# A change to a kernel

A Trainium2 kernel in Tile for eight cores. Each change is traced through the code before it is run; then its result is given, and at the end why.

## The inputs

From the reference program:

~~~python
kernel_name = 'mk_audio_tower_d1_tok_audfeat512_r4_7a1646'
~~~

The reference program's inputs, by name, type and shape, before any split over the cores:

~~~text
x: bfloat16 [16, 750, 64]
L0_tok_kernel: bfloat16 [9, 64, 128]
L0_tok_bias: bfloat16 [128]
L0_attn_Wqkv: bfloat16 [128, 384]
L0_attn_bqkv: bfloat16 [384]
L0_attn_Wout: bfloat16 [128, 128]
L0_attn_bout: bfloat16 [128]
L0_attn_ln_gamma: bfloat16 [128]
L0_attn_ln_beta: bfloat16 [128]
L0_attn_decay_logits: bfloat16 [8]
L0_ffn_W_router: bfloat16 [128, 32]
L0_ffn_b_router: bfloat16 [32]
L0_ffn_W_up: bfloat16 [8, 128, 341]
L0_ffn_b_up: bfloat16 [8, 341]
L0_ffn_W_down: bfloat16 [32, 341, 128]
L0_ffn_b_down: bfloat16 [32, 128]
~~~

## The kernel

This version passes the check below. Parts that the changes do not touch are left out, as marked.

~~~python
import numpy as np
import concourse.bass as bass
import concourse.tile as tile
from concourse import mybir
from concourse.kernels.custom_comms import mesh
from concourse.libnrt import PhysicalAddress, get_dma_mask_from_physical, logical_to_physical_core_id
F32 = mybir.dt.float32
F16 = mybir.dt.float16
BF = mybir.dt.bfloat16
I32 = mybir.dt.int32
U32 = mybir.dt.uint32
ALU = mybir.AluOpType
ACT = mybir.ActivationFunctionType
AX = mybir.AxisListType
GROUPS = [list(range(8))]
NT = 12
TOPK = 371
NROW = 11872
RND = 8
NARM = 512
ORDER = (
    "1110540215412011004001242143214525041212410411013420420111032000210120201220222100302211110010120012"
    "0010223210312212031021103133001121133052123333330232300221030131301113333332031131322123303133332000"
    "231232020102210321313320223313200030332231322302003233233"
)
NA = (3, 3)
LAM_HALF = 1.0 / (1.0 + 1e-7)
FCH = ((0, 114), (114, 114), (228, 113))
def input_shard_spec():
    full = ("core_a", "core_b", "hbm")
    return {
        "x": (full, None, None),
        "L0_ffn_W_up": (full, None, None),
        "L0_ffn_b_up": (full, None),
        "L0_ffn_W_down": (full, None, None),
        "L0_ffn_b_down": (full, None),
    }
class InOrder:
    def __init__(self, tc, eng):
        self.tc, self.eng = tc, eng
    def __getattr__(self, name):
        f = getattr(self.eng, name)
        def call(*a, **k):
            return self.tc.keep_in_program_order(f(*a, **k))
        return call
def bcast_rows(ap, n):
    return ap.partition_broadcast(n)
def kernel(tc: tile.TileContext, ins: dict, outs: list) -> None:
    nc = tc.nc
    V, S, G, T, Y = nc.vector, nc.scalar, nc.gpsimd, nc.tensor, nc.sync
    out = outs[0]
    import ml_dtypes
    eye = np.eye(128, dtype=np.float32)
    pp = np.arange(128)
    band = np.zeros((128, 4, 128), np.float32)
    for t in range(128):
        for k in range(9):
            for b, off in ((0, 0), (1, 110)):
                r = t + k + off
                band[r % 128, 2 * b + r // 128 if r < 256 else 0, t] = 1.0
    band3 = np.zeros((128, 1, 128), np.float32)
    for t in range(128):
        for k in range(9):
# ... lines 64 to 66 left out
    for t in range(128):
        for k in range(9):
            r = t + k + 110
            if r >= 256:
                band[r % 128, 0, t] = 1.0 if (t <= r % 128 <= t + 8) else 0.0
    band = np.concatenate([band, band3], axis=1)
    cols = {}
    def pack(parts, dt):
        w = sum(v.shape[1] for v in parts.values())
        arr = np.zeros((128, w), np.float32)
        o = 0
        for k_, v in parts.items():
            arr[:, o : o + v.shape[1]] = v
            cols[k_] = (o, o + v.shape[1])
            o += v.shape[1]
        return arr.astype(dt)
    slot3 = np.arange(3)[None, :] * 128 + pp[:, None]
    ke = (pp // 16) % 4
    kk = pp // 64
    offs_np = np.concatenate(
        [(2 * np.arange(4)[None, :] + kk[:, None] + 1) * 8.0 ** -(r_ + 1) for r_ in range(RND)], axis=1
    )
    one = np.ones((128, 1))
    hm = (pp[:, None] // 16 == np.arange(8)[None, :]).astype(np.float32)
    cf32 = pack(
        {
            "eye32": eye,
            "pcol": pp[:, None],
            "vm1": np.where(pp[:, None] >= 102, -1.0, 0.0),
            "islot1": slot3 + 1,
            "keep3": slot3 < TOPK,
            "junk3": np.where(slot3 < TOPK, 0, NROW + pp[:, None]),
            "offs": offs_np,
            "esel": (ke[:, None] == np.arange(4)[None, :]) * (pp[:, None] % 16 == 0) * (kk[:, None] == 0),
            "parity": (pp[:, None] // 16 % 2 == np.arange(2)[None, :]),
            "blkm32": np.repeat(hm, 17, axis=1),
            "cutc": one * (TOPK - 0.5 - np.array([[0, 0, 0, 0, 1024, 1024, 1024, 1024]])),
        },
        np.float32,
    )
    carry_np = np.ones((1, 4, 96))
    carry_np[:, :, 0] = 0
    cf16 = pack(
        {
            "eye16": eye,
            "causal": pp[:, None] <= pp[None, :],
            "su16": pp[:, None] < pp[None, :],
            "iota384": one * np.arange(384)[None, :],
            "iota_c": one * np.arange(96)[None, :],
            "zero96": np.zeros((128, 96)),
        },
        np.float16,
    )
    same = ke[:, None] == ke[None, :]
    cbf = pack(
        {
            "sel0": same * (kk[:, None] == 0),
            "sel1": same * (kk[:, None] == 1),
            "nsel0": -0.5 * same * (kk[:, None] == 0),
            "nsel1": -0.5 * same * (kk[:, None] == 1),
            "negm": np.where(pp[:, None] <= pp[None, :], 0.0, -1e30),
        },
        ml_dtypes.bfloat16,
    )
    band_d = nc.inline_tensor(band.reshape(128, 640).astype(ml_dtypes.bfloat16), name="band_d")
    cf32_d = nc.inline_tensor(cf32, name="cf32_d")
    cf16_d = nc.inline_tensor(cf16, name="cf16_d")
    eyeb_d = nc.inline_tensor(eye.astype(ml_dtypes.bfloat16), name="eyeb_d")
    cbf_d = nc.inline_tensor(cbf, name="cbf_d")
    tab_d = nc.dram_tensor("tab_d", [128 * 96, 128], F16)
    ytab_d = nc.dram_tensor("ytab_d", [NROW + 128, 128], BF)
    h2_d = nc.dram_tensor("h2_d", [1484, 128], F16)
    import contextlib
    with contextlib.ExitStack() as es:
        es.enter_context(nc.allow_low_precision(reason="counts below 256 are exact in bfloat16"))
        cp = es.enter_context(tc.sbuf_pool(name="consts", bufs=1))
        wk = es.enter_context(tc.sbuf_pool(name="work", bufs=2))
        C32 = cp.tile([128, cf32.shape[1]], F32, name="C32")
        C16 = cp.tile([128, cf16.shape[1]], F16, name="C16")
        CB = cp.tile([128, cbf.shape[1]], BF, name="CB")
        def cst(t, k_):
            return t[:, cols[k_][0] : cols[k_][1]]
        eye16, causal, su16, iota384, iota_c, zero96 = (
            cst(C16, k_) for k_ in ("eye16", "causal", "su16", "iota384", "iota_c", "zero96")
        )
        sel0, sel1, nsel0, nsel1, negm = (cst(CB, k_) for k_ in ("sel0", "sel1", "nsel0", "nsel1", "negm"))
        eye32, pcol, vm1, islot1, keep3, junk3, offs, esel, parity, blkm32, cutc = (
            cst(C32, k_)
            for k_ in ("eye32", "pcol", "vm1", "islot1", "keep3", "junk3", "offs", "esel", "parity", "blkm32", "cutc")
        )
        with tc.psum_pool(name="psum1", bufs=8) as pp1:
            def ps(shape, dt=F32):
                return pp1.tile(shape, dt, name="ps", tag="ps")
            def bc_mid(ap, n):
                return ap.unsqueeze(1).to_broadcast([ap.shape[0], n, ap.shape[1]])
            def bc_last(ap, n):
                return ap.unsqueeze(len(ap.shape)).to_broadcast(list(ap.shape) + [n])
            x = ins["x"]
            x2 = cp.tile([128, 12, 128], BF, name="x2")
            V.memset(x2[64:128, 11, :], 0.0)
            xt = x[:, :, :].flatten().tensor
            eyeb = cp.tile([128, 128], BF, name="eyeb")
            Y.dma_start(out=x2[:, 0:6, :], in_=bass.AP(xt, 0, [[64, 128], [8192, 6], [1, 128]]))
# ... lines 170 to 173 left out
            Wc = cp.tile([128, 5, 128], BF, name="Wc")
            kf = ins["L0_tok_kernel"][:, :, :].rearrange("k c f -> (k c) f")
            V.memset(Wc[64:128, 4, :], 0.0)
            lgb = cp.tile([128, 1], BF, name="lgb")
            bandt = cp.tile([128, 5, 128], BF, name="bandt")
# ... lines 179 to 182 left out
            btok = cp.tile([128, 128], BF, name="btok")
            G.dma_start(out=btok[:], in_=bcast_rows(ins["L0_tok_bias"][:], 128))
            Y.dma_start(out=C16[:], in_=cf16_d[:, :])
            Wqkv = cp.tile([128, 384], BF, name="Wqkv")
            Y.dma_start(out=Wqkv[:], in_=ins["L0_attn_Wqkv"][:, :])
            brow = cp.tile([2, 384], BF, name="brow")
            V.memset(brow[:, 0:256], 1.0)
            V.memset(brow[:, 256:384], 0.0)
            G.dma_start(out=brow[0:1, :], in_=ins["L0_attn_bqkv"][:].unsqueeze(0))
            one1 = cp.tile([128, 1], F32, name="one1")
            V.memset(one1[:], 1.0)
            neg1 = cp.tile([128, 1], F32, name="neg1")
            V.memset(neg1[:], -1.0)
            inv128 = cp.tile([128, 128], BF, name="inv128")
            V.memset(inv128[:], 1.0 / 128)
            ninv = cp.tile([2, 128], BF, name="ninv")
            V.memset(ninv[:], -1.0 / 128)
            Wz = cp.tile([128, 384], F16, name="Wz")
            Y.dma_start(out=C32[:], in_=cf32_d[:, :])
            Y.dma_start(out=CB[:], in_=cbf_d[:, :])
            Wob = cp.tile([128, 128], BF, name="Wob")
            Y.dma_start(out=Wob[:], in_=ins["L0_attn_Wout"][:, :])
            bob = cp.tile([1, 128], BF, name="bob")
            Y.dma_start(out=bob[:], in_=ins["L0_attn_bout"][:].unsqueeze(0))
            gam = cp.tile([128, 128], BF, name="gam")
            bet = cp.tile([128, 128], BF, name="bet")
            Y.dma_start(out=gam[:], in_=bcast_rows(ins["L0_attn_ln_gamma"][:], 128))
            Y.dma_start(out=bet[:], in_=bcast_rows(ins["L0_attn_ln_beta"][:], 128))
            Wr = cp.tile([128, 32], BF, name="Wr")
            Y.dma_start(out=Wr[:], in_=ins["L0_ffn_W_router"][:, :])
            brz = cp.tile([128, 32], BF, name="brz")
            V.memset(brz[:], 0.0)
            Y.dma_start(out=brz[0:1, :], in_=ins["L0_ffn_b_router"][:].unsqueeze(0))
            onesb = cp.tile([128, 128], BF, name="onesb")
            V.memset(onesb[:], 1.0)
            ones16 = cp.tile([128, 128], F16, name="ones16")
            V.memset(ones16[:], 1.0)
            ones128 = cp.tile([128, 128], F32, name="ones128")
            G.memset(ones128[:], 1.0)
            half = cp.tile([128, 12], F32, name="half")
            nhalf = cp.tile([128, 3], F32, name="nhalf")
            V.memset(half[:], 0.5)
            V.memset(nhalf[:], -0.5)
            bup16 = cp.tile([114, 3], BF, name="bup16")
            V.memset(bup16[:], 0.0)
            zero = cp.tile([128, 1500], BF, name="zero")
            V.memset(zero[:], 0.0)
            aT = cp.tile([114, 4, 3, 384], F16, name="aT")
            V.memset(aT[:, :, 2, :], 1.0)
            bout = cp.tile([128, 128], F16, name="bout")
            V.memset(bout[:], 0.0)
            rs2 = cp.tile([128, 2, 13], BF, name="rs2")
            V.memset(rs2[:, :, 12:13], 0.0)
            vx = cp.tile([128, NT, 8, 17], F16, name="vx")
            G.memset(vx[:, :, :, 16], 1.0 / 64)
            V, S, G, T = (InOrder(tc, e) for e in (V, S, G, T))
            lam = cp.tile([128, 1], F32, name="lam")
            iexp = cp.tile([128, 9], F32, name="iexp")
            pw = cp.tile([128, 9], F32, name="pw")
            qk32 = cp.tile([128, 2, 128], F32, name="qk32")
            qd = cp.tile([128, 128], F16, name="qd")
            kdp = cp.tile([128, 2, 128], F16, name="kdp")
            l128 = pw[:, 8:9]
            Wout = cp.tile([128, 128], F16, name="Wout")
            Wog = cp.tile([128, 128], F16, name="Wog")
            bog = cp.tile([128, 128], F16, name="bog")
            for n, v in enumerate((-63.0, 1.0, 2.0, 4.0, 8.0, 16.0, 32.0, 64.0, 128.0)):
                nc.vector.memset(iexp[:, n : n + 1], v)
            def s_prep(g, d):
                S.activation(lam[:], lgb[:], ACT.Exp, scale=-1.0)
                V.tensor_scalar(lam[:], lam[:], 1.0, None, ALU.add)
                V.reciprocal(lam[:], lam[:])
                yield
                G.tensor_tensor(pw[:], lam[:].to_broadcast([128, 9]), iexp[:], op=ALU.pow)
                yield
                V.tensor_copy(qk32[:, 0, 0:1], pw[:, 0:1])
                for n in range(7):
                    yield
                    w = 1 << n
                    V.tensor_scalar(qk32[:, 0, w : 2 * w], qk32[:, 0, 0:w], pw[:, 1 + n : 2 + n], None, ALU.mult)
                yield
                S.copy(qd[:], qk32[:, 0, :])
                V.reciprocal(qk32[:, 1, :], qk32[:, 0, :])
                for a in range(2):
                    V.tensor_scalar(kdp[:, a, :], qk32[:, 1, :], parity[:, a : a + 1], None, ALU.mult)
            def s_wz(g, d):
                p = ps([128, 384])
                T.matmul(p[:], inv128[:], Wqkv[:], start=True, stop=False)
                T.matmul(p[:], ninv[:], brow[:], start=False, stop=True)
                yield
                V.tensor_tensor(Wz[:], Wqkv[:], p[:], ALU.subtract)
            def s_wout(g, d):
                for src, dst, n in ((Wob, Wout, 128), (bob, bout, 1)):
                    m = wk.tile([n, 1], F32, name="wmean")
                    j = wk.tile([n, 128], F16, name="wjunk")
                    S.activation(j[:], src[:], ACT.Copy, scale=-1.0 / 128, accum_out=m[:])
                    yield
                    S.activation(dst[0:n, :], src[:], ACT.Identity, bias=m[:])
                G.tensor_tensor(Wog[:], Wout[:], gam[:], op=ALU.mult)
                G.tensor_tensor(bog[:], bout[:], gam[:], op=ALU.mult)
            xsq = cp.tile([128, 12, 64], BF, name="xsq")
            rsq = cp.tile([128, 12], F32, name="rsq")
            for a in range(2):
                sl = slice(6 * a, 6 * a + 6)
                V.tensor_tensor(xsq[:, sl, :], x2[:, sl, 0:64], x2[:, sl, 0:64], ALU.mult)
                V.tensor_reduce(rsq[:, sl], xsq[:, sl, :], AX.X, ALU.add)
            V.tensor_copy(rs2[:, 0, 0:12], rsq[:])
            V.tensor_tensor(rs2[:, 1, 0:12], rsq[:], rs2[:, 0, 0:12], ALU.subtract)
            x2T = cp.tile([128, 1536], BF, name="x2T")
            for hh in range(2):
                p = ps([128, 768], BF)
                for j in range(6):
                    T.transpose(p[:, 128 * j : 128 * j + 128], x2[:, 6 * hh + j, :], eyeb[:])
                S.copy(x2T[:, 768 * hh : 768 * hh + 768], p[:])
            wps = ps([128, 12])
            for o0, cuts in ((0, ((0, 0), (1, 1))), (6, ((2, 5), (3, 6), (4, 7)))):
                seq = [(w, c, u) for w, c in cuts for u in range(2)]
                for n, (w, c, u) in enumerate(seq):
                    T.matmul(wps[:, o0 : o0 + 6], bandt[:, w, :], rs2[:, u, c : c + 6], start=n == 0, stop=n == len(seq) - 1)
            wsq = cp.tile([128, 12], F32, name="wsq")
            V.tensor_scalar(wsq[:], wps[:], 0.0, None, ALU.max)
            scl = cp.tile([128, 12], F32, name="scl")
            GT = ((0, 3), (6, 9), (3, 6), (9, 12))
            L = {}
            def late():
                Wup = cp.tile([128, 341], BF, name="Wup")
                Y.dma_start(out=Wup[:], in_=ins["L0_ffn_W_up"][0, :, :])
                bup = cp.tile([114, 3], F32, name="bup")
                for j, (f0, fn) in enumerate(FCH):
                    Y.dma_start(out=bup16[0:fn, j : j + 1], in_=ins["L0_ffn_b_up"][0, f0 : f0 + fn].unsqueeze(1))
                Wd = cp.tile([114, 3, 4, 128], BF, name="Wd")
                for j, (f0, fn) in enumerate(FCH):
                    Y.dma_start(out=Wd[0:fn, j, :, :], in_=ins["L0_ffn_W_down"][:, f0 : f0 + fn, :].rearrange("e f h -> f e h"))
                Y.dma_start(out=Wd[113:114, 2, :, :], in_=ins["L0_ffn_b_down"][:, :].unsqueeze(0))
                Y.dma_start(out=ytab_d[:, :].flatten().rearrange("(p q e) -> p q e", p=128, q=8), in_=zero[:].unsqueeze(1).to_broadcast([128, 8, 1500]))
                L["allo"] = []
                for k, n in enumerate((256, 324, 324, 324, 256)):
                    t = cp.tile([128, 8, n], BF, name="allo_%d" % k)
                    L["allo"].append(t)
                L.update(Wup=Wup, bup=bup, Wd=Wd, aT=aT)
            h = cp.tile([128, NT, 128], F16, name="h")
            z = cp.tile([128, NT, 128], F16, name="z")
            zT = cp.tile([128, NT, 128], F16, name="zT")
            qT = cp.tile([128, NT, 128], F16, name="qT")
            kT = cp.tile([128, 2, NT, 128], F16, name="kT")
            ktok = cp.tile([128, NT, 128], F16, name="ktok")
            A = cp.tile([128, NT, 136], F16, name="A")
            o16 = cp.tile([128, NT, 128], F16, name="o16")
            hb = cp.tile([128, NT, 128], F16, name="hb")
            h2 = cp.tile([128, NT, 128], F16, name="h2")
            xf = cp.tile([128, NT, 128], F16, name="xf")
            Pg = cp.tile([128, 32, NT], F32, name="Pg")
            st = [dict() for _ in GT]
            def stats(g, d, src, name):
                mv = d["mv"] = wk.tile([128, 3, 2], F32, name=name, bufs=4)
                b6 = wk.tile([128, 3, 6], F32, name="b6", bufs=8)
                for i in range(3):
                    V.bn_stats(b6[:, i, :], src[:, GT[g][0] + i, :])
                yield
                for i in range(3):
                    V.bn_aggr(mv[:, i, :], b6[:, i, :])
                yield
                d["r"] = rstd(mv[:, :, 1])
            def rstd(var):
                r = wk.tile([128, 3], F32, name="rstd", bufs=8)
                G.tensor_scalar(r[:], var, 1e-5, None, ALU.add)
                G.tensor_tensor(r[:], r[:], nhalf[:], op=ALU.pow)
                return r
            def s_conv(g, d):
                p = d["p"] = ps([128, 3, 128])
                for i in range(3):
                    t = GT[g][0] + i
                    o = 750 * (t // 6) + 128 * (t % 6)
                    for j in range(5):
                        T.matmul(p[:, i, :], x2T[:, o + 2 * j : o + 2 * j + 128], Wc[:, j, :], start=(j == 0), stop=(j == 4))
            def s_scl(g, d):
                t0, t1 = GT[g]
                if g != 3:
# ... lines 361 to 366 left out
                    yield
                    V.tensor_scalar(sc, sc, 1e-7, None, ALU.add)
                    V.reciprocal(sc, sc)
                    V.tensor_scalar(sc, sc, 1.0, LAM_HALF, ALU.min, ALU.mult)
            def s_tanh(g, d):
                for i in range(3):
                    t = GT[g][0] + i
                    S.activation(h[:, t, :], d["p"][:, i, :], ACT.Tanh, scale=scl[:, t : t + 1])
            def s_relu(g, d):
                hs = h[:, GT[g][0] : GT[g][1], :]
                V.tensor_tensor(hs, hs, bc_mid(btok[:], 3), ALU.add)
                V.tensor_scalar(hs, hs, 0.0, None, ALU.max)
                yield
                yield from stats(g, d, h, "mv1")
            def s_z(g, d):
                for i in range(3):
                    t = GT[g][0] + i
                    V.tensor_scalar(z[:, t, :], h[:, t, :], d["mv"][:, i, 0:1], d["r"][:, i : i + 1], ALU.subtract, ALU.mult)
            def tr3(g, src, dst, bias=None):
                p = ps([128, 3, 128], F16)
                for i in range(3):
                    T.transpose(p[:, i, :], src[:, GT[g][0] + i, :], eye16)
                yield
                if bias is None:
                    S.copy(dst, p[:])
                else:
                    S.activation(dst, p[:], ACT.Identity, bias=bias)
            def s_zt(g, d):
                yield from tr3(g, z, zT[:, GT[g][0] : GT[g][1], :], one1[:])
            def s_qkv(g, d):
                sl = slice(*GT[g])
                d["pqk"] = []
                for w in range(2):
                    p = ps([128, 3, 128])
                    T.matmul(p[:], Wz[:, 128 * w : 128 * w + 128], zT[:, sl, :], start=True, stop=True)
                    d["pqk"].append(p)
                    yield
                p = d["pv"] = ps([128, 3, 128])
                for i in range(3):
                    T.matmul(p[:, i, :], zT[:, GT[g][0] + i, :], Wz[:, 256:384], start=True, stop=True)
            def s_elu(g, d):
                sl = slice(*GT[g])
                u = {}
                for w in (1, 0):
                    e = wk.tile([128, 3, 128], F16, name="e", bufs=8)
# ... lines 412 to 423 left out
            def s_ktok(g, d):
                p = ps([128, 3, 128])
                for i in range(3):
                    t = GT[g][0] + i
                    for a in range(2):
                        T.matmul(p[:, i, :], kT[:, a, t, :], eye16, start=(a == 0), stop=(a == 1))
                yield
                S.copy(ktok[:, GT[g][0] : GT[g][1], :], p[:])
# ... lines 432 to 444 left out
            def s_score(a):
                def f(g, d):
                    sT = d["sT%d" % a] = wk.tile([128, 4, 3, 128], F16, name="sT", bufs=8)
# ... lines 448 to 465 left out
            def s_out(g, d):
                po = d["po"] = ps([128, 3, 8, 17])
                for i in range(3):
                    t = GT[g][0] + i
                    for hh in range(8):
                        sT = d["sT%d" % (hh % 2)]
                        if t % 6:
                            T.matmul(po[:, i, hh, :], qT[:, t, :], A[:, t, 17 * hh : 17 * hh + 17], start=True, stop=False)
                        T.matmul(po[:, i, hh, :], sT[:, hh // 2, i, :], vx[:, t, hh, :], start=not t % 6, stop=True)
                    yield
            def s_norm(g, d):
                po = d["po"]
                den = wk.tile([128, 3, 8], F32, name="den", bufs=4)
                V.tensor_scalar(den[:], po[:, :, :, 16], 1e-5 * 4 / 64, None, ALU.add)
                V.reciprocal(den[:], den[:])
                V.tensor_tensor(
                    o16[:, GT[g][0] : GT[g][1], :].rearrange("p i (h e) -> p i h e", h=8), po[:, :, :, 0:16], bc_last(den[:], 16), ALU.mult
                )
            def s_proj(g, d):
                oT = wk.tile([128, 3, 128], F16, name="oT", bufs=4)
                yield from tr3(g, o16, oT[:])
                yield
                for key, w, b in (("pp", Wout, bout), ("pg", Wog, bog)):
                    p = d[key] = ps([128, 3, 128])
                    T.matmul(p[:], ones16[:], bc_mid(b[:], 3), start=True, stop=False)
                    for i in range(3):
                        T.matmul(p[:, i, :], oT[:, i, :], w[:], start=False, stop=(i == 2))
                    yield
            def s_ln2(g, d):
                var = wk.tile([128, 3], F32, name="var2", bufs=4)
                for i in range(3):
                    j = wk.tile([128, 128], F16, name="sqj", bufs=4)
                    S.activation(j[:], d["pp"][:, i, :], ACT.Square, scale=128.0**-0.5, accum_out=var[:, i : i + 1])
                yield
                d["r"] = rstd(var[:])
            def s_h2(g, d):
                sl = slice(*GT[g])
                for i in range(3):
                    t = GT[g][0] + i
                    V.scalar_tensor_tensor(h2[:, t, :], d["pg"][:, i, :], d["r"][:, i : i + 1], hb[:, t, :], ALU.mult, ALU.add)
                yield
                yield from stats(g, d, h2, "mv3")
# ... lines 508 to 513 left out
            def s_xf(g, d):
                for i in range(3):
                    t = GT[g][0] + i
                    V.tensor_scalar(xf[:, t, :], h2[:, t, :], d["mv"][:, i, 0:1], d["r"][:, i : i + 1], ALU.subtract, ALU.mult)
            def s_router(g, d):
                xfT = wk.tile([128, 3, 128], F16, name="xfT", bufs=4)
                yield from tr3(g, xf, xfT[:])
                yield
                p = d["pl"] = ps([128, 3, 32])
                T.matmul(p[:], onesb[:], bc_mid(brz[:], 3), start=True, stop=False)
                for i in range(3):
                    T.matmul(p[:, i, :], xfT[:, i, :], Wr[:], start=False, stop=(i == 2))
            def s_soft(g, d):
                lg = wk.tile([128, 3, 32], F32, name="lg", bufs=4)
                mx = wk.tile([128, 3], F32, name="mx", bufs=4)
                V.tensor_reduce(mx[:], d["pl"][:], AX.X, ALU.max)
                V.tensor_tensor(lg[:], d["pl"][:], bc_last(mx[:], 32), ALU.subtract)
                yield
                S.activation(lg[:], lg[:], ACT.Exp)
                d["lg"], d["mx"] = lg, mx
            def s_prob(g, d):
                lg, mx = d["lg"], d["mx"]
                V.tensor_reduce(mx[:], lg[:], AX.X, ALU.add)
                V.reciprocal(mx[:], mx[:])
                V.tensor_tensor(Pg[:, :, GT[g][0] : GT[g][1]].rearrange("p g i -> p i g"), lg[:], bc_last(mx[:], 32), ALU.mult)
                if g >= 2:
                    i = GT[g][1] - 1
                    V.tensor_scalar(Pg[96:128, :, i], Pg[96:128, :, i], vm1[96:128, :], None, ALU.add)
            stages = [s_scl, s_conv, s_tanh, s_relu, s_z, s_zt, s_qkv, s_elu, s_ktok, s_score(0), s_state, s_score(1),
                      s_out, s_norm, s_proj, s_ln2, s_h2, s_xf, s_router, s_soft, s_prob]
            V, S, G, T = nc.vector, nc.scalar, nc.gpsimd, nc.tensor
            late()
            def chain(fs, g, d):
                for f in fs:
                    r = f(g, d)
                    if r is not None:
                        yield from r
                    yield
            streams = [chain(stages, g, st[g]) for g in range(4)]
            streams += [chain([s_prep], 0, {}), chain([s_wz, s_wout], 0, {})]
            V, S, G, T = (InOrder(tc, e) for e in (V, S, G, T))
            for c in ORDER:
                next(streams[int(c)], None)
            S.copy(L["bup"][:], bup16[:])
            V, S, G, T = nc.vector, nc.scalar, nc.gpsimd, nc.tensor
            h2f = cp.tile([128, 1484], F16, name="h2f")
            Y.dma_start(out=h2f[:], in_=h2_d[:, :].flatten().rearrange("(p e) -> p e", p=128))
        pp_ = es.enter_context(tc.psum_pool(name="psum", bufs=4))
        pp2 = es.enter_context(tc.psum_pool(name="psum2", bufs=2))
        def ps(shape, dt=F32):
            return pp_.tile(shape, dt, name="ps", tag="ps")
        allo = L["allo"]
        Wup, bup, Wd, aT = L["Wup"], L["bup"], L["Wd"], L["aT"]
        PT = cp.tile([128, 8, 4, NT], F32, name="PT")
        mesh.tile_mesh_alltoall_device(
# ... lines 569 to 583 left out
        PE_ = cp.tile([128, 4, 8, NT], F32, name="PE_")
        CC = cp.tile([128, 2, 4, 16], F32, name="CC")
        rest = cp.tile([128, 4, 96], F32, name="rest")
        V.tensor_copy(PE_[:].rearrange("p e r i -> p r e i"), PT[:])
        PEv = PE_[:].rearrange("p e r i -> p e (r i)")
        for e in range(4):
            V.max(out=CC[:, 0, e, 0:8], in_=PEv[:, e, :])
        for e in range(4):
            V.match_replace(out=rest[:, e, :], in_to_replace=CC[:, 0, e, 0:8], in_values=PEv[:, e, :], imm_value=-1.0)
        for e in range(4):
            V.max(out=CC[:, 0, e, 8:16], in_=rest[:, e, :])
        V.tensor_copy(CC[:, 1, :, :], CC[:, 0, :, :])
        pE = ps([128, 128])
        T.transpose(pE[:], CC[:].rearrange("p k e j -> p (k e j)"), eye32)
        ET = cp.tile([128, 128], F32, name="ET")
        S.copy(ET[:], pE[:])
        base = wk.tile([128, 1], F32, name="base")
        V.memset(base[:], 0.0)
        thr = wk.tile([128, 4], F32, name="thr")
        V.tensor_copy(thr[:], offs[:, 0:4])
        for rd in range(RND):
            cnt = wk.tile([128, 2], BF, name="cnt")
            sgn = wk.tile([128, 2], BF, name="sgn")
            for q in range(2):
                junk = wk.tile([128, 128], BF, name="junk", bufs=4)
                S.activation(junk[:], ET[:], ACT.Sign, bias=thr[:, 2 + q : 3 + q], scale=-1.0, accum_out=sgn[:, q : q + 1])
                junk = wk.tile([128, 128], BF, name="junk", bufs=4)
                V.tensor_scalar(junk[:], ET[:], thr[:, q : q + 1], None, ALU.is_ge, ALU.add, accum_out=cnt[:, q : q + 1])
            p = ps([128, 8])
            T.matmul(p[:, 0:2], sel0, cnt[:], start=True, stop=True)
            T.matmul(p[:, 2:4], sel1, cnt[:], start=True, stop=True)
            T.matmul(p[:, 4:6], nsel0, sgn[:], start=True, stop=True)
            T.matmul(p[:, 6:8], nsel1, sgn[:], start=True, stop=True)
            if rd < RND - 1:
                ob = wk.tile([128, 4], F32, name="ob")
                V.tensor_scalar(ob[:], offs[:, 4 * rd + 4 : 4 * rd + 8], base[:], None, ALU.add)
            acc = wk.tile([128, 1], F32, name="acc")
            j8 = wk.tile([128, 8], F32, name="j8")
            step = 8.0 ** -(rd + 1)
            V.scalar_tensor_tensor(j8[:], p[:], 0.0, cutc, ALU.add, ALU.is_ge, accum_out=acc[:])
            if rd < RND - 1:
                thr = wk.tile([128, 4], F32, name="thr")
                V.scalar_tensor_tensor(thr[:], acc[:].to_broadcast([128, 4]), step, ob[:], ALU.mult, ALU.add)
            base2 = wk.tile([128, 1], F32, name="base")
            V.scalar_tensor_tensor(base2[:], acc[:], step, base[:], ALU.mult, ALU.add)
            base = base2
        S.activation(sgn[:, 0:1], sgn[:, 1:2], ACT.Silu)
        be = wk.tile([128, 4], F32, name="be")
        V.tensor_scalar(be[:], esel, base[:], None, ALU.mult)
        pth = ps([128, 4])
        T.matmul(pth[:], ones128[:], be[:], start=True, stop=True)
        th4 = cp.tile([128, 4], F32, name="th4")
        V.tensor_copy(th4[:], pth[:])
        sel = cp.tile([128, 4, 96], F16, name="sel")
        cum = cp.tile([128, 4, 96], F16, name="cum")
        end = cp.tile([128, 4], F32, name="end")
        fld = cp.tile([128, 4, 194], F16, name="fld")
        S.copy(fld[:, :, 96:192], PEv)
        V.tensor_copy(fld[:, :, 193], pcol.to_broadcast([128, 4]))
        c3 = cp.tile([128, 4, 3], F32, name="c3")
        w3 = cp.tile([128, 4, 3], F32, name="w3")
        p3 = cp.tile([128, 4, 3], F32, name="p3")
        gidx = cp.tile([128, 4, 3], U32, name="gidx")
        yidx = cp.tile([128, 4, 3], U32, name="yidx")
        Xg = cp.tile([128, 4, 3, 128], F16, name="Xg")
        eo = cp.tile([128, 4, 3, 128], BF, name="eo")
        hold = {}
        def pick(e):
            V.tensor_scalar(sel[:, e, :], PEv[:, e, :], th4[:, e : e + 1], None, ALU.is_ge)
            V.tensor_tensor_scan(cum[:, e, :], sel[:, e, :], zero96, 0.0, ALU.add, ALU.add)
            pof = ps([128, 1])
            T.matmul(pof[:], su16, cum[:, e, 95:96], start=True, stop=True)
            V.tensor_tensor(fld[:, e, 0:96], cum[:, e, :], sel[:, e, :], ALU.mult)
            V.tensor_copy(fld[:, e, 192:193], pof[:])
            V.tensor_tensor(end[:, e : e + 1], pof[:], cum[:, e, 95:96], ALU.add)
            oh0 = wk.tile([128, 384], F16, name="oh0")
            V.tensor_scalar(oh0[:], iota384, fld[:, e, 192:193], None, ALU.is_ge)
            oh = wk.tile([128, 384], F16, name="oh")
            V.scalar_tensor_tensor(oh[:], iota384, end[:, e : e + 1], oh0[:], ALU.is_lt, ALU.mult)
            pr = pp2.tile([128, 3, 256], F32, name="pr", tag="pr")
            for j in range(3):
                T.matmul(pr[:, j, 0:194], oh[:, 128 * j : 128 * j + 128], fld[:, e, :], start=True, stop=True)
            js = wk.tile([128, 3], F32, name="js")
            V.scalar_tensor_tensor(js[:], islot1, 0.0, pr[:, :, 192], ALU.add, ALU.subtract)
            mt = wk.tile([128, 3, 96], F16, name="mt", bufs=4)
            V.tensor_tensor(mt[:], pr[:, :, 0:96], bc_last(js[:], 96), ALU.is_equal)
            mc = wk.tile([128, 3, 96], F16, name="mc")
            V.tensor_tensor(mc[:], mt[:], bc_mid(iota_c, 3), ALU.mult)
            V.tensor_reduce(c3[:, e, :], mc[:], AX.X, ALU.add)
            V.scalar_tensor_tensor(gidx[:, e, :], pr[:, :, 193], 96.0, c3[:, e, :], ALU.mult, ALU.add)
            V.tensor_copy(p3[:, e, :], pr[:, :, 193])
            mw = hold[e] = wk.tile([128, 3, 96], F16, name="mw", bufs=4)
            V.tensor_tensor(mw[:], pr[:, :, 96:192], mt[:], ALU.mult)
        def gather(e):
            for j in range(3):
                tc.keep_in_program_order(
                    G.indirect_dma_start(
                        out=Xg[:, e, j, :],
                        out_offset=None,
                        in_=tab_d[:, :],
                        in_offset=bass.IndirectOffsetOnAxis(ap=gidx[:, e, j : j + 1], axis=0),
                    )
                )
        def weigh(e):
            mw = hold[e]
            V.tensor_reduce(w3[:, e, :], mw[:], AX.X, ALU.add)
            qi = wk.tile([128, 3], I32, name="qi")
            qf = wk.tile([128, 3], F32, name="qf")
            yx = wk.tile([128, 3], F32, name="yx")
            V.tensor_scalar(qi[:], c3[:, e, :], -2.5, 1.0 / 6, ALU.add, ALU.mult)
            V.scalar_tensor_tensor(yx[:], c3[:, e, :], 128.0, p3[:, e, :], ALU.mult, ALU.add)
            V.tensor_copy(qf[:], qi[:])
            V.scalar_tensor_tensor(yx[:], qf[:], -26.0, yx[:], ALU.mult, ALU.add)
            V.tensor_tensor(yx[:], yx[:], keep3, ALU.mult)
            V.tensor_tensor(yidx[:, e, :], yx[:], junk3, ALU.add)
        scattered = [[] for _ in range(4)]
        acc_of = {}
        xg_of = {}
        def load(e, i):
            pt = ps([128, 128], F16)
            T.transpose(pt[:], Xg[:, e, i, :], eye16)
            xgT = wk.tile([128, 128], F16, name="xgT", bufs=4)
            S.copy(xgT[:], pt[:])
            xg_of[e, i] = xgT
        def up(e, i):
            xgT = xg_of[e, i]
            p = acc_of[e, i] = ps([128, 4, 128])
            for j, (f0, fn) in enumerate(FCH):
                T.matmul(p[0:fn, j, :], Wup[:, f0 : f0 + fn], xgT[:], start=True, stop=True)
            for j, (f0, fn) in enumerate(FCH):
                S.activation(aT[0:fn, e, j, 128 * i : 128 * i + 128], p[0:fn, j, :], ACT.Silu, bias=bup[0:fn, j : j + 1])
        def down(e, i):
            p = acc_of[e, i]
            for j in range(3):
                T.matmul(p[:, 3, :], aT[:, e, j, 128 * i : 128 * i + 128], Wd[:, j, e, :], start=(j == 0), stop=(j == 2))
            S.activation(eo[:, e, i, :], p[:, 3, :], ACT.Copy, scale=w3[:, e, i : i + 1])
            d = tc.keep_in_program_order(
                G.indirect_dma_start(
                    out=ytab_d[:, :],
                    out_offset=bass.IndirectOffsetOnAxis(ap=yidx[:, e, i : i + 1], axis=0),
                    in_=eo[:, e, i, :],
                    in_offset=None,
                    compute_op=ALU.add,
                )
            )
            for o in scattered[e]:
                tc.declare_no_dep(d.ins, o.ins, reason="rows of one expert are distinct")
            scattered[e].append(d)
        pick(0)
        gather(0)
        pick(1)
        gather(1)
        weigh(0)
        pick(2)
        weigh(1)
        S = InOrder(tc, S)
        tiles = [(e, i) for e in range(4) for i in range(3)]
        NTL = len(tiles)
        for n in range(NTL + 2):
# ... lines 743 to 756 left out
        S = nc.scalar
        pieces = ((0, 256), (256, 324), (580, 324), (904, 324), (1228, 256))
        NP = len(pieces)
        ysrc = ytab_d[0:NROW].flatten().rearrange("(s p e) -> p s e", s=8, p=128)
        yr = [cp.tile([128, 8, an], BF, name="yr%d" % k) for k, (a0, an) in enumerate(pieces)]
        fin = [cp.tile([128, an], BF, name="fin%d" % k) for k, (a0, an) in enumerate(pieces)]
        of = out[:, :, :].flatten().rearrange("(r p e) -> p r e", r=8, p=128)
        with tc.collective(replica_groups=GROUPS, shared_outs=[t[:] for t in yr + allo], sems=2 * NP + 1) as cc:
            def spread(k):
                a0, an = pieces[k]
                inc = cc.remote_dma_broadcast_einops(
                    yr[k][:],
                    ysrc[:, :, a0 : a0 + an],
                    remote_sem=cc.sems[k],
                    rearrange="R p S e -> S p R e",
                    local_sem=cc.sems[2 * NP],
                )
                cc.wait_inc(cc.sems[k], inc, acquire=[yr[k][:]])
            def fold(k):
                a0, an = pieces[k]
                pair = wk.tile([128, 2, 512], F16, name="pair")
                V.tensor_tensor(pair[:, :, 0:an], yr[k][:, 4:6, :], yr[k][:, 6:8, :], ALU.add)
                p = ps([128, 512])
                T.matmul(p[:, 0:an], eye16, h2f[:, a0 : a0 + an], start=True, stop=False)
                for r in range(4):
                    T.matmul(p[:, 0:an], eyeb[:], yr[k][:, r, :], start=False, stop=False)
                for r in range(2):
                    T.matmul(p[:, 0:an], eye16, pair[:, r, 0:an], start=False, stop=(r == 1))
                hn = an // 2
                S.copy(fin[k][:, 0:hn], p[:, 0:hn])
                V.tensor_copy(fin[k][:, hn:an], p[:, hn:an])
            def collect(k):
# ... lines 789 to 823 left out
~~~

## The check

Each version is built for the chip and then run in the instruction-level simulator with its race detector on. The run must end, and the outputs must be finite and agree with the reference within bounds. A version can fail by a data race, a semaphore race, a deadlock, NaN or inf, wrong values, a read of memory that it has not written, or a refusal by the build. The simulator fills memory that was never written with NaN and refuses most reads of bytes that still belong to an earlier tile. Tile gives a tile its slot at its first write; tiles of one tag take their slots in the order in which the code first writes them, while other ready work may be reordered; a deadlock over slots is found when the kernel is built.

## Change 1, to the kernel above

~~~diff
--- before.py
+++ after.py
@@ -17,6 +17,7 @@
 TOPK = 371
 NROW = 11872
 RND = 8
+EARLY = 4
 NARM = 512
 ORDER = (
     "1110540215412011004001242143214525041212410411013420420111032000210120201220222100302211110010120012"
@@ -94,9 +95,9 @@
             "pcol": pp[:, None],
             "vm1": np.where(pp[:, None] >= 102, -1.0, 0.0),
             "islot1": slot3 + 1,
-            "keep3": slot3 < TOPK,
-            "junk3": np.where(slot3 < TOPK, 0, NROW + pp[:, None]),
-            "offs": offs_np,
+            "junkrow": np.broadcast_to(NROW + pp[:, None], (128, 3)),
+            "offs": np.concatenate([offs_np, one * 8.0 ** -(np.arange(RND)[None, :] + 1)], axis=1),
+            "ubsel": 1.0001 * (kk[:, None] == 0) * (pp[:, None] % 16 == 2) * (ke[:, None] == ke[None, :]),
             "esel": (ke[:, None] == np.arange(4)[None, :]) * (pp[:, None] % 16 == 0) * (kk[:, None] == 0),
             "parity": (pp[:, None] // 16 % 2 == np.arange(2)[None, :]),
             "blkm32": np.repeat(hm, 17, axis=1),
@@ -150,9 +151,9 @@
             cst(C16, k_) for k_ in ("eye16", "causal", "su16", "iota384", "iota_c", "zero96")
         )
         sel0, sel1, nsel0, nsel1, negm = (cst(CB, k_) for k_ in ("sel0", "sel1", "nsel0", "nsel1", "negm"))
-        eye32, pcol, vm1, islot1, keep3, junk3, offs, esel, parity, blkm32, cutc = (
+        eye32, pcol, vm1, islot1, junkrow, offs, ubsel, esel, parity, blkm32, cutc = (
             cst(C32, k_)
-            for k_ in ("eye32", "pcol", "vm1", "islot1", "keep3", "junk3", "offs", "esel", "parity", "blkm32", "cutc")
+            for k_ in ("eye32", "pcol", "vm1", "islot1", "junkrow", "offs", "ubsel", "esel", "parity", "blkm32", "cutc")
         )
         with tc.psum_pool(name="psum1", bufs=8) as pp1:
             def ps(shape, dt=F32):
@@ -558,8 +559,8 @@
             V, S, G, T = nc.vector, nc.scalar, nc.gpsimd, nc.tensor
             h2f = cp.tile([128, 1484], F16, name="h2f")
             Y.dma_start(out=h2f[:], in_=h2_d[:, :].flatten().rearrange("(p e) -> p e", p=128))
-        pp_ = es.enter_context(tc.psum_pool(name="psum", bufs=4))
-        pp2 = es.enter_context(tc.psum_pool(name="psum2", bufs=2))
+        pp_ = es.enter_context(tc.psum_pool(name="psum", bufs=5))
+        pp2 = es.enter_context(tc.psum_pool(name="psum2", bufs=3))
         def ps(shape, dt=F32):
             return pp_.tile(shape, dt, name="ps", tag="ps")
         allo = L["allo"]
@@ -597,11 +598,20 @@
         T.transpose(pE[:], CC[:].rearrange("p k e j -> p (k e j)"), eye32)
         ET = cp.tile([128, 128], F32, name="ET")
         S.copy(ET[:], pE[:])
-        base = wk.tile([128, 1], F32, name="base")
-        V.memset(base[:], 0.0)
-        thr = wk.tile([128, 4], F32, name="thr")
-        V.tensor_copy(thr[:], offs[:, 0:4])
-        for rd in range(RND):
+        ub = wk.tile([128, 1], F32, name="ub")
+        V.tensor_reduce(ub[:], ET[:], AX.X, ALU.max)
+        pu = ps([128, 1])
+        T.matmul(pu[:], ubsel, ub[:], start=True, stop=True)
+        ub2 = wk.tile([128, 1], F32, name="ub2")
+        V.tensor_copy(ub2[:], pu[:])
+        sof = cp.tile([128, 5 * RND], F32, name="sof")
+        V.tensor_scalar(sof[:], offs, ub2[:], None, ALU.mult)
+        cut = {}
+        cut["base"] = wk.tile([128, 1], F32, name="base")
+        V.memset(cut["base"][:], 0.0)
+        cut["thr"] = sof[:, 0:4]
+        def narrow(rd):
+            base, thr = cut["base"], cut["thr"]
             cnt = wk.tile([128, 2], BF, name="cnt")
             sgn = wk.tile([128, 2], BF, name="sgn")
             for q in range(2):
@@ -616,30 +626,35 @@
             T.matmul(p[:, 6:8], nsel1, sgn[:], start=True, stop=True)
             if rd < RND - 1:
                 ob = wk.tile([128, 4], F32, name="ob")
-                V.tensor_scalar(ob[:], offs[:, 4 * rd + 4 : 4 * rd + 8], base[:], None, ALU.add)
+                V.tensor_scalar(ob[:], sof[:, 4 * rd + 4 : 4 * rd + 8], base[:], None, ALU.add)
             acc = wk.tile([128, 1], F32, name="acc")
             j8 = wk.tile([128, 8], F32, name="j8")
-            step = 8.0 ** -(rd + 1)
+            step = sof[:, 4 * RND + rd : 4 * RND + rd + 1]
             V.scalar_tensor_tensor(j8[:], p[:], 0.0, cutc, ALU.add, ALU.is_ge, accum_out=acc[:])
             if rd < RND - 1:
-                thr = wk.tile([128, 4], F32, name="thr")
-                V.scalar_tensor_tensor(thr[:], acc[:].to_broadcast([128, 4]), step, ob[:], ALU.mult, ALU.add)
+                t = wk.tile([128, 4], F32, name="thr")
+                V.scalar_tensor_tensor(t[:], acc[:].to_broadcast([128, 4]), step, ob[:], ALU.mult, ALU.add)
+                cut["thr"] = t[:]
             base2 = wk.tile([128, 1], F32, name="base")
             V.scalar_tensor_tensor(base2[:], acc[:], step, base[:], ALU.mult, ALU.add)
-            base = base2
-        S.activation(sgn[:, 0:1], sgn[:, 1:2], ACT.Silu)
-        be = wk.tile([128, 4], F32, name="be")
-        V.tensor_scalar(be[:], esel, base[:], None, ALU.mult)
-        pth = ps([128, 4])
-        T.matmul(pth[:], ones128[:], be[:], start=True, stop=True)
-        th4 = cp.tile([128, 4], F32, name="th4")
-        V.tensor_copy(th4[:], pth[:])
+            cut["base"], cut["sgn"] = base2, sgn
+        def per_expert(name):
+            be = wk.tile([128, 4], F32, name="be")
+            V.tensor_scalar(be[:], esel, cut["base"][:], None, ALU.mult)
+            pth = ps([128, 4])
+            T.matmul(pth[:], ones128[:], be[:], start=True, stop=True)
+            th = cp.tile([128, 4], F32, name=name)
+            V.tensor_copy(th[:], pth[:])
+            return th
+        for rd in range(EARLY):
+            narrow(rd)
+        th4 = per_expert("th4")
         sel = cp.tile([128, 4, 96], F16, name="sel")
         cum = cp.tile([128, 4, 96], F16, name="cum")
         end = cp.tile([128, 4], F32, name="end")
-        fld = cp.tile([128, 4, 194], F16, name="fld")
-        S.copy(fld[:, :, 96:192], PEv)
-        V.tensor_copy(fld[:, :, 193], pcol.to_broadcast([128, 4]))
+        fld = cp.tile([128, 4, 98], F16, name="fld")
+        fldw = cp.tile([128, 4, 96], F16, name="fldw")
+        V.tensor_copy(fld[:, :, 97], pcol.to_broadcast([128, 4]))
         c3 = cp.tile([128, 4, 3], F32, name="c3")
         w3 = cp.tile([128, 4, 3], F32, name="w3")
         p3 = cp.tile([128, 4, 3], F32, name="p3")
@@ -654,26 +669,25 @@
             pof = ps([128, 1])
             T.matmul(pof[:], su16, cum[:, e, 95:96], start=True, stop=True)
             V.tensor_tensor(fld[:, e, 0:96], cum[:, e, :], sel[:, e, :], ALU.mult)
-            V.tensor_copy(fld[:, e, 192:193], pof[:])
+            V.tensor_copy(fld[:, e, 96:97], pof[:])
             V.tensor_tensor(end[:, e : e + 1], pof[:], cum[:, e, 95:96], ALU.add)
             oh0 = wk.tile([128, 384], F16, name="oh0")
-            V.tensor_scalar(oh0[:], iota384, fld[:, e, 192:193], None, ALU.is_ge)
-            oh = wk.tile([128, 384], F16, name="oh")
+            V.tensor_scalar(oh0[:], iota384, fld[:, e, 96:97], None, ALU.is_ge)
+            oh = wk.tile([128, 384], F16, name="oh", bufs=4)
             V.scalar_tensor_tensor(oh[:], iota384, end[:, e : e + 1], oh0[:], ALU.is_lt, ALU.mult)
-            pr = pp2.tile([128, 3, 256], F32, name="pr", tag="pr")
+            pr = pp2.tile([128, 3, 98], F32, name="pr", tag="pr")
             for j in range(3):
-                T.matmul(pr[:, j, 0:194], oh[:, 128 * j : 128 * j + 128], fld[:, e, :], start=True, stop=True)
+                T.matmul(pr[:, j, :], oh[:, 128 * j : 128 * j + 128], fld[:, e, :], start=True, stop=True)
             js = wk.tile([128, 3], F32, name="js")
-            V.scalar_tensor_tensor(js[:], islot1, 0.0, pr[:, :, 192], ALU.add, ALU.subtract)
+            V.scalar_tensor_tensor(js[:], islot1, 0.0, pr[:, :, 96], ALU.add, ALU.subtract)
             mt = wk.tile([128, 3, 96], F16, name="mt", bufs=4)
             V.tensor_tensor(mt[:], pr[:, :, 0:96], bc_last(js[:], 96), ALU.is_equal)
             mc = wk.tile([128, 3, 96], F16, name="mc")
             V.tensor_tensor(mc[:], mt[:], bc_mid(iota_c, 3), ALU.mult)
             V.tensor_reduce(c3[:, e, :], mc[:], AX.X, ALU.add)
-            V.scalar_tensor_tensor(gidx[:, e, :], pr[:, :, 193], 96.0, c3[:, e, :], ALU.mult, ALU.add)
-            V.tensor_copy(p3[:, e, :], pr[:, :, 193])
-            mw = hold[e] = wk.tile([128, 3, 96], F16, name="mw", bufs=4)
-            V.tensor_tensor(mw[:], pr[:, :, 96:192], mt[:], ALU.mult)
+            V.scalar_tensor_tensor(gidx[:, e, :], pr[:, :, 97], 96.0, c3[:, e, :], ALU.mult, ALU.add)
+            V.tensor_copy(p3[:, e, :], pr[:, :, 97])
+            hold[e] = (oh, mt)
         def gather(e):
             for j in range(3):
                 tc.keep_in_program_order(
@@ -685,7 +699,13 @@
                     )
                 )
         def weigh(e):
-            mw = hold[e]
+            oh, mt = hold[e]
+            V.scalar_tensor_tensor(fldw[:, e, :], PEv[:, e, :], hold["th"][:, e : e + 1], PEv[:, e, :], ALU.is_ge, ALU.mult)
+            pr = pp2.tile([128, 3, 96], F32, name="prw", tag="pr")
+            for j in range(3):
+                T.matmul(pr[:, j, :], oh[:, 128 * j : 128 * j + 128], fldw[:, e, :], start=True, stop=True)
+            mw = wk.tile([128, 3, 96], F16, name="mw")
+            V.tensor_tensor(mw[:], pr[:], mt[:], ALU.mult)
             V.tensor_reduce(w3[:, e, :], mw[:], AX.X, ALU.add)
             qi = wk.tile([128, 3], I32, name="qi")
             qf = wk.tile([128, 3], F32, name="qf")
@@ -694,8 +714,10 @@
             V.scalar_tensor_tensor(yx[:], c3[:, e, :], 128.0, p3[:, e, :], ALU.mult, ALU.add)
             V.tensor_copy(qf[:], qi[:])
             V.scalar_tensor_tensor(yx[:], qf[:], -26.0, yx[:], ALU.mult, ALU.add)
-            V.tensor_tensor(yx[:], yx[:], keep3, ALU.mult)
-            V.tensor_tensor(yidx[:, e, :], yx[:], junk3, ALU.add)
+            V.tensor_tensor(yx[:], yx[:], junkrow, ALU.subtract)
+            kx = wk.tile([128, 3], F32, name="kx")
+            V.scalar_tensor_tensor(kx[:], w3[:, e, :], 0.0, yx[:], ALU.is_gt, ALU.mult)
+            V.tensor_tensor(yidx[:, e, :], kx[:], junkrow, ALU.add)
         scattered = [[] for _ in range(4)]
         acc_of = {}
         xg_of = {}
@@ -731,8 +753,14 @@
             scattered[e].append(d)
         pick(0)
         gather(0)
+        narrow(4)
         pick(1)
         gather(1)
+        narrow(5)
+        narrow(6)
+        narrow(7)
+        S.activation(cut["sgn"][:, 0:1], cut["sgn"][:, 1:2], ACT.Silu)
+        hold["th"] = per_expert("thf")
         weigh(0)
         pick(2)
         weigh(1)
~~~

### Trace

1. Hunks in order.
 - `EARLY = 4`: how many search rounds run before the picks.
 - C32 packing: `keep3` and `junk3` go; `junkrow` (3 columns) and `ubsel` (128) come; `offs` grows from 32 to 40 columns. The unpacking names follow.
 - PSUM pools: psum 4 to 5, psum2 2 to 3.
 - Search: new `ub`, `pu`, `ub2`, `sof`; the loop becomes `narrow(rd)`, the final sum `per_expert(name)`.
 - `fld` shrinks to 98 columns; `fldw` is new.
 - `pick`: columns 192/193 become 96/97, `pr` becomes [128,3,98], `oh` has 4 buffers, `hold[e] = (oh, mt)`.
 - `weigh`: a second product under tag `pr`, final threshold, junk rows chosen by `w3 > 0`.
 - Driver: rounds 4 to 7 sit among the picks, then Silu and `thf`.

2. Constants. `offs_np` is 4·8 = 32 columns and the steps add 8, so `sof` of 5·8 = 40 fits. The step slice for rd=0 is column 32, for rd=4 column 36, for rd=7 column 39. `ubsel` broadcasts [128,1]·[128,1]·[128,128] to [128,128]. `junkrow` is [128,3], matching `yx`. All are F32, and SBUF grows by under 3 KiB before the savings in `mw`.

3. Is `ub` a true upper bound? CC flattens as k·64 + e·16 + j, so row 16e+2 of ET holds each partition's third largest value for expert e. `ubsel` selects exactly `kk == 0`, `pp % 16 == 2` and the same expert. For output row m, `pu[m]` is 1.0001 times the maximum over 128 partitions of the third largest. At most two values per partition can exceed that maximum, so at most 256 values lie above it. Since 256 < 371, the 371st value lies below the scaled bound. Rounds partition [0, ub) into eight, and the top threshold never reaches the cut.

4. Rounds by hand. rd=0 reads `sof[:, 0:4]`, which are (2k+kk+1)/8·ub. The eight sums in `p` go against `cutc`, and `acc` counts the passing thresholds. `ob` takes `sof[:, 4:8]` plus base; `t` = acc·step + ob. rd=3 leaves `cut["thr"]` for round 4, and `ob` reads columns 16:20. rd=7 skips `ob` and `thr`. All partitions of one expert share `ub2` and `acc`, so their bases agree. The thresholds are no longer dyadic: fp32 rounding of about 1e-8 is comparable to the last step ub·2^-24. That could drop or add a token lying exactly at the cut. The probabilities already come through F16 intermediates, so such a borderline swap is within the noise the comparison must already absorb; this is a small risk, not a certain fault.

5. Buffers of two in `wk`. `base` tiles: the initial one, then one per round. `per_expert("th4")` reads round 3's tile before round 5's tile reuses its slot in code order. The deferred AP `cut["thr"]` is read by `narrow(4)` ahead of round 5's write to that slot. `thf` reads round 7's base. `th4` and `thf` are distinct names in the one-buffer pool. Silu writes `sgn[:, 0:1]` after round 7's matmuls read it, a WAR that Tile tracks.

6. PSUM. Old `pr`: 3·256·4 = 3072 B, two banks, times 2 gives 4, plus 4 makes 8. New `pr`: 3·98·4 = 1176 B, one bank, times 3, plus 5 makes 8 banks. `prw` is 1152 B under the same tag. Three `start=True` matmuls share a bank; each is complete by itself, and the Trainium skill's PSUM page says `first_mm` clears bits, not data, so the earlier columns keep their values.

7. Can the slots lock? First writes of tag `pr` go pr0, pr1, prw0, pr2, prw1. prw0 needs `thf`, hence rounds 4 to 7, which need `ps` slots but no `pr` slot. Each pr is released by reads inside its own pick or weigh. The order of `ps` is p4, pof1, p5, p6, p7, pth, pof2, none depending on a later one. `oh` and `mt` live from pick to weigh, with four buffers for four experts. No cycle appears. The calls for experts 2 and 3 partly lie in left-out lines.

8. Does early picking lose a winner? The base after four rounds is below the final threshold, so the early set contains the final one. Slots stop at 384, leaving 13 extras. The bin is ub/4096 wide. With log-probabilities of spread s over 11872 tokens, about 840/s tokens per unit log lie at the cut. For s=1, with ub about 2.3 times the threshold, the bin holds about 0.5; for s=0.2, about 1.2. Overflow would need a spread near 0.02. The input scale is not printed, so this remains a modest question.

9. Weights. `fldw` = (PEv ≥ th)·PEv in F16, transported by the same `oh`; `mt` selects the column. A winner gets its probability. An extra gets 0, as does an empty slot: its `pr` is 0 while js ≥ 372, so `mt` is 0 and gidx is 0, a legal row. `down` scales by w3 = 0, so extras add zero.

10. Indices. `yx - junkrow`, masked by `w3 > 0`, plus `junkrow`, gives yx for winners and NROW+p otherwise. Values stay under 12000, exact in F32 and in bounds of NROW+128. Within one DMA partitions differ, so rows differ.

11. Are rows distinct across one expert's three DMAs? `declare_no_dep(... "rows of one expert are distinct")` removes their ordering. Before, junk slots were 371 to 383, all in i=2, p = 115 to 127. Now an extra may occupy slot p in i=0 or i=1 and also go to NROW+p. If, say, slot 120 is an extra, DMA 0 and DMA 2 both accumulate on row NROW+120. The Trainium skill's DMA page warns that accumulates on the same bytes may lose additions. Here both addends are zero, and `ysrc = ytab_d[0:NROW]` never reads those rows, so values cannot change. Whether the detector compares dynamic rows is not visible. With roughly one extra per expert over 32 experts, a collision is possible but not certain.

12. Operand legality. `tensor_tensor(mw, pr, mt)` has one PSUM input. `step`, `hold["th"]` and `ub2` are F32 [128,1] pointer scalars in SBUF. The `pu` matmul is F32 on both sides. `fld` columns 0:96, 96 and 97 are all written before the 98-wide matmul, and `fldw[:, e, :]` is written before its matmul. `keep3` and `junk3` have no printed reader left; `hold[e]` is set by `pick` first.

13. Weighing. Bound, search, bank count and slot order close. The riskiest new access is the scatter to `junkrow` under the no-dependency declaration; `ysrc = ytab_d[0:NROW]` with zero addends keeps the output right, leaving only a data-dependent race report. Overflow past 384 ranks next, as wrong values. The forecast is a pass, with the race as the main doubt.

Verdict before the run: it passes the check (chance of passing: 77 in 100).

### Result

The version failed with a data race.

~~~text
concourse.bass_interp.WorkerRaceCondition: Worker process crashed during simulation: 1 (exit code 1), 2 (exit code 1), 8 (exit code 1)
Worker 1 raised bass_rust.RaceCondition: Single-core race (core 0)
READ(ytab_d) without proper synchronization with prior op WRITE(ytab_d) that updates DMASW6_88 to 48, but this READ only waited on DMASW6_88 >= 32. Both are SDMA packets (numbered per (queue, engine) ring, over the whole run, in the order their producers registered them): prior is packet #22 on SWDGE queue 0 (qPoolDynamic) engine 14; current is packet #23 on SWDGE queue 0 (qPoolDynamic) engine 14: same ring (engine 14), but no packet from #22 up to (not including) #23 carries DMB, and a bit on the later packet itself orders nothing before it. Remedy: DMB on the earlier packet (or one between t [cut]
Prior Instruction I-1890 :  PL DMACopy wait:S[Activation_88]>=152 out=[dt.bfloat16@ytab_d_set:[[128, 12000], [1, 128]]] in=[dt.bfloat16@eo_1424_set+896:[[1536, 128], [1, 128]], dt.uint32@yidx_1422_set+7:[[12, 128], [1, 1]], R[Pool_last_index_1888]] queue=qPoolDynamic mode=Copy oob_is_err=True cce_op=AluOpType.add single_packet=False ant_dge_precooked=False  update:S[DMASW6_88]+=16 layer=timed_kernel
Current Instruction I-1908 :  PL DMACopy wait:S[Activation_88]>=157 out=[dt.bfloat16@ytab_d_set:[[128, 12000], [1, 128]]] in=[dt.bfloat16@eo_1424_set+1024:[[1536, 128], [1, 128]], dt.uint32@yidx_1422_set+8:[[12, 128], [1, 1]], R[Pool_last_index_1906]] queue=qPoolDynamic mode=Copy oob_is_err=True cce_op=AluOpType.add single_packet=False ant_dge_precooked=False  update:S[DMASW7_88]+=16 layer=timed_kernel
~~~

## Trying a fix

Step 11's collision: prior I-1890 (eo+896, yidx+7) is expert 2, i=1; current I-1908 (eo+1024, yidx+8) is i=2; the READ of ytab_d belongs to its add. The message is cut. A repair must give each slot its own junk row, zeroed beforehand, so the declaration becomes true.

~~~diff
--- before.py
+++ after.py
@@ -96,5 +96,5 @@
             "vm1": np.where(pp[:, None] >= 102, -1.0, 0.0),
             "islot1": slot3 + 1,
-            "junkrow": np.broadcast_to(NROW + pp[:, None], (128, 3)),
+            "junkrow": NROW + slot3,
             "offs": np.concatenate([offs_np, one * 8.0 ** -(np.arange(RND)[None, :] + 1)], axis=1),
             "ubsel": 1.0001 * (kk[:, None] == 0) * (pp[:, None] % 16 == 2) * (ke[:, None] == ke[None, :]),
@@ -136,5 +136,5 @@
     cbf_d = nc.inline_tensor(cbf, name="cbf_d")
     tab_d = nc.dram_tensor("tab_d", [128 * 96, 128], F16)
-    ytab_d = nc.dram_tensor("ytab_d", [NROW + 128, 128], BF)
+    ytab_d = nc.dram_tensor("ytab_d", [NROW + 384, 128], BF)
     h2_d = nc.dram_tensor("h2_d", [1484, 128], F16)
     import contextlib
@@ -316,5 +316,5 @@
                     Y.dma_start(out=Wd[0:fn, j, :, :], in_=ins["L0_ffn_W_down"][:, f0 : f0 + fn, :].rearrange("e f h -> f e h"))
                 Y.dma_start(out=Wd[113:114, 2, :, :], in_=ins["L0_ffn_b_down"][:, :].unsqueeze(0))
-                Y.dma_start(out=ytab_d[:, :].flatten().rearrange("(p q e) -> p q e", p=128, q=8), in_=zero[:].unsqueeze(1).to_broadcast([128, 8, 1500]))
+                Y.dma_start(out=ytab_d[:, :].flatten().rearrange("(p q e) -> p q e", p=128, q=16), in_=zero[:, 0:766].unsqueeze(1).to_broadcast([128, 16, 766]))
                 L["allo"] = []
                 for k, n in enumerate((256, 324, 324, 324, 256)):
~~~

Slot 128·i+p now owns row NROW+128·i+p, so the three scatters of one expert share no row. The largest index, 12255, is exact in F32 and inside 12256 rows. Zeroing covers 128·16·766 = 12256·128 elements, and the zero tile keeps its size. Left are more than 384 early picks, values at the cut, and any left-out line that assumes 12000 rows; none looks likely, since scattered collisions fit about one extra per expert. Chance of passing: 88 in 100.

The patched version passed the check.

The run confirms that a junk row per slot removes the reported race; it does not show the more-than-384 case for other inputs, and the patched version was not run on a chip. The patch cures the fault by making the declaration true, with no order added and no overlap lost, at the price of 256 more rows in `ytab_d`. A junk row per slot is one repair, not the only one as the word "must" suggests: without the declaration Tile would order the three scatters, at the cost of their overlap. The forecast guessed that no left-out line assumes 12000 rows.

## Why change 1 failed

Accumulates with no wait between them must touch distinct bytes; the Trainium skill's DMA page gives this rule. Before the change, only slots 371 to 383 took junk rows, all in the scatter of i=2, so the declaration held.

On a chip an addition may be lost, but all addends there are zero and `ysrc = ytab_d[0:NROW]` skips those rows. Only the checker objects.

The trace in hindsight. Step 11 found the place and then let it go: "values cannot change" and "a collision is possible but not certain". A race is a failure by itself, whatever the values. Its example, an extra in slot 120, already meets the empty slot 376, and it had "roughly one extra per expert"; what it left out was the chance of a meeting over all experts. Each expert has 384 slots and `TOPK = 371` winners, so 13 slots take junk rows even with extras. With one extra, the 12 empty slots share their p with 24 of the 372 slots it can take, about one chance in fifteen, and with about one extra in each of 32 experts a meeting somewhere is likely. Step 8 estimated what the whole bin holds, and step 11 took that for the extras. Only values between the bin's lower edge and the cut are extras, about half of it on average. At half an extra per expert a meeting somewhere is still more likely than not. Step 13 rightly ranked this race first, but carried the same error into its forecast of a pass. The overflow named in step 8 is untouched by the repair, and the patched version passed.

To carry over. When a change alters which rows a scatter hits and a `declare_no_dep` rests on those rows being distinct, list every index value across all the DMAs it covers, dummy rows included, and weigh the chance of a repeat over all experts and cores; zero addends do not excuse it.
